# A change to a kernel

A Trainium2 kernel in raw Bass. Each change is traced through the code before it is run; then its result is given, and at the end why.

## The inputs

From the reference program:

~~~python
kernel_name = 'mk_dlrm_tower_d1_rec_r8_8b0d45'
~~~

The reference program's inputs, by name, type and shape:

~~~text
dense_ctx: float32 [2048, 16]
ids: int32 [2048, 39]
tbl_0: float32 [12500, 64]
tbl_1: float32 [125000, 64]
tbl_2: float32 [1000, 64]
tbl_3: float32 [1250, 64]
tbl_4: float32 [125000, 64]
tbl_5: float32 [1000, 64]
tbl_6: float32 [125000, 64]
tbl_7: float32 [1000, 64]
tbl_8: float32 [1000, 64]
tbl_9: float32 [1250, 64]
tbl_10: float32 [1250, 64]
tbl_11: float32 [12500, 64]
tbl_12: float32 [1000, 64]
tbl_13: float32 [12500, 64]
tbl_14: float32 [1000, 64]
tbl_15: float32 [1250, 64]
tbl_16: float32 [1250, 64]
tbl_17: float32 [1250, 64]
tbl_18: float32 [1250, 64]
tbl_19: float32 [1000, 64]
tbl_20: float32 [1000, 64]
tbl_21: float32 [12500, 64]
tbl_22: float32 [1000, 64]
tbl_23: float32 [1000, 64]
tbl_24: float32 [1250, 64]
tbl_25: float32 [12500, 64]
tbl_26: float32 [12500, 64]
tbl_27: float32 [1250, 64]
tbl_28: float32 [1000, 64]
tbl_29: float32 [1000, 64]
tbl_30: float32 [1000, 64]
tbl_31: float32 [12500, 64]
tbl_32: float32 [1000, 64]
tbl_33: float32 [1250, 64]
tbl_34: float32 [1250, 64]
tbl_35: float32 [1000, 64]
tbl_36: float32 [1250, 64]
tbl_37: float32 [1000, 64]
tbl_38: float32 [1000, 64]
W_top1: float32 [272, 512]
b_top1: float32 [512]
W_top2: float32 [512, 256]
b_top2: float32 [256]
W_top3: float32 [256, 1]
L0_rec_p_weight: float32 [4096, 256]
~~~

## The kernel

This version passes the check below.

~~~python
import concourse.bass as bass
from concourse import mybir
from contextlib import ExitStack
BATCH = 2048
EMB = 64
OUTER = 256
HID1 = 512
HID2 = 256
DENSE = 16
P = 128
TILES = BATCH // P
CHUNK_TILES = 4
CHUNKS = TILES // CHUNK_TILES
CB = CHUNK_TILES * P
GATHER_SLOTS = 8
ROWS_P = 125
SMALL_J, MID_J = 8, 10
N_SMALL, N_MID = 16, 4
N_HOT = N_SMALL + N_MID
N_FIRST = 12
SEGMENTS = [(0, N_FIRST, SMALL_J), (N_FIRST, N_SMALL - N_FIRST, SMALL_J), (N_SMALL, N_MID, MID_J)]
BUILT = [0, N_FIRST * SMALL_J, N_SMALL * SMALL_J]
J = [SMALL_J] * N_SMALL + [MID_J] * N_MID
START = [sum(J[:n]) for n in range(N_HOT)]
KT = sum(J)
SLOTS = 4
NARROW = 2
ROTS = EMB // 2
TURN = ROTS // 2
PAIR_TILES = ROTS // 2
PRODS = 3
SPAN = TURN + PAIR_TILES + P
def split_tables(rows):
    small = [f for f, r in enumerate(rows) if r == SMALL_J * ROWS_P][:N_SMALL]
    mid = [f for f, r in enumerate(rows) if r == MID_J * ROWS_P][:N_MID]
    hot = small + mid
    return hot, [f for f in range(len(rows)) if f not in hot]
def tower(nc, dense_t, ids, ids_hot, tables, w1, b1, w2, b2, w3, pair_a, pair_b, eye, turns, row_of, out):
    fp32, bf16, fp16, i32 = mybir.dt.float32, mybir.dt.bfloat16, mybir.dt.float16, mybir.dt.int32
    fp32r = mybir.dt.float32r
    ALU = mybir.AluOpType
    ACT = mybir.ActivationFunctionType
    AX = mybir.AxisListType
    FIELDS = len(tables)
    hot, cold = split_tables([t.shape[0] for t in tables])
    COLD = len(cold)
    FLAT = N_HOT * BATCH // P
    ids_rows = nc.dram_tensor("ids_rows", (N_HOT, BATCH), fp16)
    with ExitStack() as ctx:
        def sb(name, shape, dt):
            return ctx.enter_context(nc.sbuf_tensor(name, shape, dt))
        def ps(name, shape):
            return ctx.enter_context(nc.psum_tensor(name, shape, fp32))
        def sem(name):
            return ctx.enter_context(nc.semaphore(name))
        index = sb("index", [P, GATHER_SLOTS, FIELDS], i32)
        gathered = sb("gathered", [P, GATHER_SLOTS, COLD, EMB], fp32)
        cold_sum = sb("cold_sum", [P, TILES, EMB], fp32)
        ids_raw = sb("ids_raw", [P, FLAT], i32)
        ids_h = sb("ids_h", [P, FLAT], fp16)
        ids_bc = sb("ids_bc", [P, 2, BATCH], fp16)
        eye_sb = sb("eye_sb", [P, P], fp32)
        turn_sb = sb("turn_sb", [P, SPAN + 2 * P], fp32)
        turn_r = sb("turn_r", [P, SPAN + 2 * P], fp32r)
        row_sb = sb("row_sb", [P, SMALL_J + MID_J], fp32)
        stage = sb("stage", [P, 2, MID_J * EMB], fp32)
        halves = sb("halves", [P, 2, MID_J, 2 * EMB], fp32r)
        onehot = sb("onehot", [P, SLOTS, BATCH], fp32r)
        narrow = sb("narrow", [P, NARROW, BATCH], bf16)
        wa = sb("wa", [P, PAIR_TILES + 1, OUTER], fp32)
        late = sb("late", [P, (PAIR_TILES + 1) * OUTER], fp32)
        wb = late[:, :].rearrange("p (k o) -> p k o", k=PAIR_TILES + 1)
        z_sb = late[:, 0:2 * CB].rearrange("p (m b) -> p m b", m=2)
        h1_sb = late[:, 2 * CB:6 * CB].rearrange("p (m b) -> p m b", m=4)
        h2_sb = late[:, 6 * CB:8 * CB].rearrange("p (m b) -> p m b", m=2)
        w_last = sb("w_last", [P, OUTER], fp32r)
        w1_sb = sb("w1_sb", [P, OUTER // P, HID1], fp32)
        w1d_raw = sb("w1d_raw", [DENSE, HID1], fp32)
        w1d_parts = sb("w1d_parts", [DENSE, 2, HID1], fp32r)
        w1d_four = sb("w1d_four", [4 * DENSE, HID1], fp32)
        w1d_sb = sb("w1d_sb", [4 * DENSE, HID1], fp32r)
        w2_sb = sb("w2_sb", [P, HID1 // P, HID2], fp32)
        w3_sb = sb("w3_sb", [P, HID2 // P], fp32)
        b1_sb = sb("b1_sb", [P, HID1 // P], fp32)
        b2_sb = sb("b2_sb", [P, HID2 // P], fp32)
        dense_raw = sb("dense_raw", [4 * DENSE, BATCH], fp32)
        dense_sb = sb("dense_sb", [4 * DENSE, BATCH], fp32r)
        acc_sb = sb("acc_sb", [P, CB], fp32)
        s_rep = sb("s_rep", [P, CB], fp32)
        s_parts = sb("s_parts", [P, CB], fp32r)
        prod = sb("prod", [P, PRODS, CB], fp32)
        prod_last = sb("prod_last", [P, CB], fp32r)
        y_sb = sb("y_sb", [1, BATCH], fp32)
        acc_ps = ps("acc_ps", [P, CHUNKS, CB])
        rot_ps = ps("rot_ps", [P, 2, CB])
        z_ps = ps("z_ps", [P, 2, CB])
        index_landed = [sem(f"index_landed{i}") for i in range(GATHER_SLOTS)]
        ids_landed = sem("ids_landed")
        ids_cast = sem("ids_cast")
        ids_stored = sem("ids_stored")
        ids_bc_landed = [sem(f"ids_bc_landed{i}") for i in range(2)]
        row_landed = sem("row_landed")
        const_landed = sem("const_landed")
        table_landed = [sem(f"table_landed{i}") for i in range(2)]
        pair_w_landed = sem("pair_w_landed")
        dense_landed = sem("dense_landed")
        weight_landed = sem("weight_landed")
        tile_landed = [sem(f"tile_landed{i}") for i in range(GATHER_SLOTS)]
        tiles_begun = sem("tiles_begun")
        slot_free = sem("slot_free")
        high_ready = sem("high_ready")
        low_ready = sem("low_ready")
        direct_ready = sem("direct_ready")
        narrow_ready = sem("narrow_ready")
        wide_ready = sem("wide_ready")
        hot_free = sem("hot_free")
        cold_added = sem("cold_added")
        acc_copied = sem("acc_copied")
        fold_done = sem("fold_done")
        rep_copied = sem("rep_copied")
        s_high_ready = sem("s_high_ready")
        s_parts_ready = sem("s_parts_ready")
        pair_w_ready = sem("pair_w_ready")
        w_last_high = sem("w_last_high")
        dense_high = sem("dense_high")
        w1d_ready = sem("w1d_ready")
        dense_ready = sem("dense_ready")
        w1d_placed = sem("w1d_placed")
        w1d_copied = sem("w1d_copied")
        turns_ready = sem("turns_ready")
        rot_done = sem("rot_done")
        prod_ready = sem("prod_ready")
        last_high = sem("last_high")
        prod_used = sem("prod_used")
        z_copied = sem("z_copied")
        h1_done = sem("h1_done")
        h1_ready = sem("h1_ready")
        h2_done = sem("h2_done")
        h2_ready = sem("h2_ready")
        y_done = sem("y_done")
        y_copied = sem("y_copied")
        out_landed = sem("out_landed")
        STEPS = PAIR_TILES + 1
        block = ctx.enter_context(nc.Block())
        def next_rows(g):
            return SEGMENTS[g + 1][2] if g + 1 < len(SEGMENTS) else None
        @block.sync
        def _(sp):
            ids_tiles = ids.rearrange("(t p) f -> p t f", p=P)
            def load_table(n):
                sp.dma_start(stage[0:ROWS_P, n % 2, 0:J[n] * EMB],
                             tables[hot[n]].rearrange("(p j) e -> p (j e)", j=J[n])).then_inc(table_landed[n % 2], 16)
            def load_ids(n):
                sp.dma_start(ids_bc[:, n % 2, :], bass.AP(ids_rows, n * BATCH, [[0, P], [1, BATCH]]))\
                    .then_inc(ids_bc_landed[n % 2], 16)
            def next_indices(begin, end):
                for t in range(begin, end):
                    sp.wait_ge(tile_landed[t % GATHER_SLOTS], t // GATHER_SLOTS * 16 * COLD)
                    sp.dma_start(index[:, t % GATHER_SLOTS, :], ids_tiles[:, t, :])\
                        .then_inc(index_landed[t % GATHER_SLOTS], 16)
            sp.dma_start(ids_raw[:, :], bass.AP(ids_hot.tensor, 0, [[FLAT, P], [1, FLAT]])).then_inc(ids_landed, 16)
            sp.dma_start(index[:, 0, :], ids_tiles[:, 0, :]).then_inc(index_landed[0], 16)
            load_table(0)
            sp.dma_start(row_sb[:, :], row_of).then_inc(row_landed, 16)
            load_table(1)
            sp.wait_ge(ids_cast, 1)
            sp.dma_start(bass.AP(ids_rows, 0, [[FLAT, P], [1, FLAT]]), ids_h[:, :]).then_inc(ids_stored, 16)
            sp.wait_ge(ids_stored, 16)
            load_ids(0)
            load_ids(1)
            for u in range(1, GATHER_SLOTS):
                sp.dma_start(index[:, u, :], ids_tiles[:, u, :]).then_inc(index_landed[u], 16)
            for n in range(2, N_HOT):
                sp.wait_ge(low_ready, n - 1)
                load_table(n)
                sp.wait_ge(narrow_ready, START[n - 1] // 2)
                load_ids(n)
                if n == 4:
                    sp.dma_start(eye_sb[:, :], eye).then_inc(const_landed, 16)
                    sp.dma_start(turn_sb[:, :], turns).then_inc(const_landed, 16)
                    sp.dma_start(wa[:, :, :], pair_a).then_inc(pair_w_landed, 16)
                if n == 6:
                    sp.dma_start(wb[0:EMB, 0, :], pair_b[0:EMB, 0, :]).then_inc(pair_w_landed, 16)
                    sp.dma_start(wb[:, 1:, :], pair_b[:, 1:, :]).then_inc(pair_w_landed, 16)
                if n == 8:
                    for i in range(4):
                        sp.dma_start(dense_raw[i * DENSE:(i + 1) * DENSE, :], dense_t).then_inc(dense_landed, 16)
                    sp.dma_start(w1d_raw[:, :], w1[OUTER:OUTER + DENSE, :]).then_inc(dense_landed, 16)
                    sp.dma_start(w1_sb[:, :, :], w1[0:OUTER, :].rearrange("(k p) m -> p k m", p=P))\
                        .then_inc(weight_landed, 16)
                    sp.dma_start(w2_sb[:, :, :], w2.rearrange("(k p) m -> p k m", p=P)).then_inc(weight_landed, 16)
                    with nc.allow_non_contiguous_dma(reason="a few hundred single elements"):
                        sp.dma_start(w3_sb[:, :], w3.rearrange("(k p) o -> p (k o)", p=P)).then_inc(weight_landed, 16)
                        sp.dma_start(b1_sb[:, :], b1.rearrange("(k p) -> p k", p=P)).then_inc(weight_landed, 16)
                        sp.dma_start(b2_sb[:, :], b2.rearrange("(k p) -> p k", p=P)).then_inc(weight_landed, 16)
                if n == N_SMALL - 1:
                    next_indices(GATHER_SLOTS, GATHER_SLOTS + CHUNK_TILES)
            sp.wait_ge(w1d_ready, 2)
            for i in range(4):
                sp.dma_start(w1d_four[i * DENSE:(i + 1) * DENSE, :], w1d_parts[:, i % 2, :].bitcast(fp32))\
                    .then_inc(w1d_placed, 16)
            next_indices(GATHER_SLOTS + CHUNK_TILES, TILES)
            sp.wait_ge(y_copied, CHUNKS)
            sp.dma_start(out.rearrange("b o -> o b"), y_sb[:, :]).then_inc(out_landed, 16)
            sp.wait_ge(out_landed, 16)
        @block.gpsimd
        def _(pool):
            with pool.Fori(0, TILES // GATHER_SLOTS) as turn:
                for u in range(GATHER_SLOTS):
                    pool.wait_ge(index_landed[u], (turn + 1) * 16)
                    pool.wait_ge(slot_free, turn * GATHER_SLOTS + u + 1)
                    pool.sem_inc(tiles_begun, 1)
                    for g, f in enumerate(cold):
                        nc.gpsimd.indirect_dma_start(
                            out=gathered[:, u, g, :], out_offset=None, in_=tables[f],
                            in_offset=bass.IndirectOffsetOnAxis(ap=index[:, u, f:f + 1], axis=0),
                        ).then_inc(tile_landed[u], 16)
        def rows_of(h, j):
            return (stage[0:ROWS_P, h, 0:j * EMB].rearrange("p (j e) -> p j e", e=EMB),
                    halves[0:ROWS_P, h, 0:j, 0:EMB], halves[0:ROWS_P, h, 0:j, EMB:2 * EMB])
        @block.scalar
        def _(act):
            act.sem_inc(wide_ready, NARROW)
            def high(h, j):
                rows, hi, _ = rows_of(h, j)
                nc.scalar.activation(hi, rows, ACT.Copy).then_inc(high_ready, 1)
            def pair(g, m, behind):
                first, _, j_count = SEGMENTS[g]
                for h in range(2):
                    for j in range(j_count):
                        q = h * j_count + j
                        if j == j_count // 2 and (h == 0 or behind):
                            act.wait_ge(table_landed[1 - h], m * 16 + (first // 2 + 1 + h) * 16)
                            act.wait_ge(hot_free, m * (2 * j_count) + (BUILT[g] + h * j_count + SLOTS))
                            high(1 - h, behind if h else j_count)
                        if j % 2:
                            act.wait_ge(narrow_ready, m * j_count + (BUILT[g] // 2 + q // 2 + 1))
                            act.wait_ge(hot_free, m * (2 * j_count) + (BUILT[g] + q + 1))
                            nc.scalar.activation(onehot[0:ROWS_P, q % SLOTS, :], narrow[0:ROWS_P, q // 2 % NARROW, :],
                                                 ACT.Copy).then_inc(wide_ready, 1)
            act.wait_ge(table_landed[0], 16)
            high(0, J[0])
            for g, (_, n, j) in enumerate(SEGMENTS):
                with act.Fori(0, n // 2 - 1) as m:
                    pair(g, m, j)
                pair(g, n // 2 - 1, next_rows(g))
            act.wait_ge(weight_landed, 16 * 5)
            def relu(layer, sb_out, bank, bias, done, ready, count):
                act.wait_ge(done, count)
                nc.scalar.activation(sb_out, bank, ACT.Relu, bias=bias).then_inc(ready, 1)
            def hidden2(c, m):
                relu(2, h2_sb[:, m, :], z_ps[:, m, :], b2_sb[:, m:m + 1], h2_done, h2_ready, 2 * c + m + 1)
            def output(c):
                act.wait_ge(y_done, c + 1)
                nc.scalar.activation(y_sb[:, c * CB:(c + 1) * CB], acc_ps[0:1, c, :], ACT.Copy).then_inc(y_copied, 1)
            for c in range(CHUNKS):
                act.wait_ge(cold_added, c + 1)
                nc.scalar.activation(acc_sb[:, :], acc_ps[:, c, :], ACT.Copy).then_inc(acc_copied, 1)
                if c:
                    hidden2(c - 1, 0)
                act.wait_ge(fold_done, 2 * c + 1)
                nc.scalar.activation(s_rep[:, :], rot_ps[:, 0, :], ACT.Copy).then_inc(rep_copied, 1)
                if c:
                    hidden2(c - 1, 1)
                    output(c - 1)
                act.wait_ge(prod_used, (c + 1) * STEPS)
                for m in range(2):
                    nc.scalar.activation(z_sb[:, m, :], z_ps[:, m, :], ACT.Copy).then_inc(z_copied, 1)
                for m in range(4):
                    relu(1, h1_sb[:, m, :], (rot_ps, z_ps)[m // 2][:, m % 2, :], b1_sb[:, m:m + 1],
                         h1_done, h1_ready, 4 * c + m + 1)
            hidden2(CHUNKS - 1, 0)
            hidden2(CHUNKS - 1, 1)
            output(CHUNKS - 1)
        @block.vector
        def _(dve):
            dve.sem_inc(slot_free, GATHER_SLOTS)
            dve.wait_ge(ids_landed, 16)
            nc.vector.tensor_copy(ids_h[:, :], ids_raw[:, :]).then_inc(ids_cast, 1)
            dve.wait_ge(row_landed, 16)
            def low(h, j):
                rows, hi, lo = rows_of(h, j)
                nc.vector.tensor_tensor(lo, rows, hi.bitcast(fp32), ALU.subtract).then_inc(low_ready, 1)
            def pair(g, m, behind):
                first, _, j_count = SEGMENTS[g]
                for h in range(2):
                    dve.wait_ge(ids_bc_landed[h], m * 16 + (first // 2 + 1) * 16)
                    for j in range(j_count):
                        q = h * j_count + j
                        column = (j_count - SMALL_J) * SMALL_J // 2 + j
                        if j % 2:
                            dve.wait_ge(wide_ready, m * j_count + (BUILT[g] // 2 + q // 2 + 1))
                            target, ready = narrow[0:ROWS_P, q // 2 % NARROW, :], narrow_ready
                        else:
                            dve.wait_ge(hot_free, m * (2 * j_count) + (BUILT[g] + q + 1))
                            target, ready = onehot[0:ROWS_P, q % SLOTS, :], direct_ready
                        nc.vector.tensor_scalar(target, ids_bc[0:ROWS_P, h, :], row_sb[0:ROWS_P, column:column + 1],
                                                None, ALU.is_equal).then_inc(ready, 1)
                        if j == j_count - 1 and (h == 0 or behind):
                            dve.wait_ge(high_ready, m * 2 + (first + h + 2))
                            low(1 - h, behind if h else j_count)
            def sum_tile(t):
                slot = t % GATHER_SLOTS
                dve.wait_ge(tile_landed[slot], (t // GATHER_SLOTS + 1) * 16 * COLD)
                nc.vector.tensor_reduce(cold_sum[:, t, :], gathered[:, slot, :, :].rearrange("p g e -> p e g"),
                                        AX.X, ALU.add).then_inc(slot_free, 1)
            dve.wait_ge(high_ready, 1)
            low(0, J[0])
            for g, (_, n, j) in enumerate(SEGMENTS):
                with dve.Fori(0, n // 2 - 1) as m:
                    pair(g, m, j)
                pair(g, n // 2 - 1, next_rows(g))
                if g == 0:
                    for t in range(CHUNK_TILES):
                        sum_tile(t)
                if g == 1:
                    dve.wait_ge(dense_landed, 16 * 5)
                    nc.vector.tensor_copy(w1d_parts[:, 0, :], w1d_raw[:, :]).then_inc(w1d_ready, 1)
                    dve.wait_ge(w1d_ready, 1)
                    nc.vector.tensor_tensor(w1d_parts[:, 1, :], w1d_raw[:, :], w1d_parts[:, 0, :].bitcast(fp32),
                                            ALU.subtract).then_inc(w1d_ready, 1)
            def pair_weights(k):
                rows = P if k else EMB
                nc.vector.tensor_tensor(wa[0:rows, k, :], wa[0:rows, k, :], wb[0:rows, k, :], ALU.add)\
                    .then_inc(pair_w_ready, 1)
            BETWEEN = [PAIR_TILES // 4 + 3 * u for u in range(CHUNK_TILES)]
            def products(c):
                dve.wait_ge(fold_done, 2 * c + 2)
                nc.vector.tensor_copy(s_parts[:, :], rot_ps[:, 1, :]).then_inc(s_high_ready, 1)
                dve.wait_ge(s_high_ready, c + 1)
                nc.vector.tensor_tensor(s_parts[EMB:P, :], rot_ps[EMB:P, 1, :], s_parts[EMB:P, :].bitcast(fp32),
                                        ALU.subtract).then_inc(s_parts_ready, 1)
                dve.wait_ge(rep_copied, c + 1)
                for k in range(STEPS):
                    n = c * STEPS + k
                    if c == 0:
                        pair_weights(k)
                    dve.wait_ge(rot_done, n + 1)
                    if n >= PRODS:
                        dve.wait_ge(prod_used, n + 1 - PRODS)
                    nc.vector.tensor_tensor(prod[:, n % PRODS, :], rot_ps[:, k % 2, :], s_rep[:, :], ALU.mult)\
                        .then_inc(prod_ready, 1)
                    if c == 0 and k in BETWEEN:
                        sum_tile(CHUNK_TILES + BETWEEN.index(k))
                last = prod[:, (c * STEPS + PAIR_TILES) % PRODS, :]
                dve.wait_ge(prod_ready, (c + 1) * STEPS)
                nc.vector.tensor_copy(prod_last[:, :], last).then_inc(last_high, 1)
                dve.wait_ge(last_high, 2 * c + 1)
                nc.vector.tensor_tensor(prod_last[EMB:P, :], last[EMB:P, :], prod_last[EMB:P, :].bitcast(fp32),
                                        ALU.subtract).then_inc(last_high, 1)
                if c == 0:
                    dve.wait_ge(pair_w_ready, STEPS)
                    nc.vector.tensor_copy(w_last[:, :], wa[:, PAIR_TILES, :]).then_inc(w_last_high, 1)
                    dve.wait_ge(w_last_high, 1)
                    for at in (ROTS, 3 * ROTS):
                        part = w_last[at:at + ROTS, :]
                        nc.vector.tensor_tensor(part, wa[at:at + ROTS, PAIR_TILES, :], part.bitcast(fp32),
                                                ALU.subtract).then_inc(w_last_high, 1)
            dve.wait_ge(const_landed, 16 * 2)
            nc.vector.tensor_copy(turn_r[:, :], turn_sb[:, :]).then_inc(turns_ready, 1)
            dve.wait_ge(pair_w_landed, 16 * 3)
            for c in range(CHUNKS):
                products(c)
                if c == 0:
                    nc.vector.tensor_copy(dense_sb[:, :], dense_raw[:, :]).then_inc(dense_high, 1)
                    dve.wait_ge(dense_high, 1)
                    nc.vector.tensor_tensor(dense_sb[2 * DENSE:4 * DENSE, :], dense_raw[2 * DENSE:4 * DENSE, :],
                                            dense_sb[2 * DENSE:4 * DENSE, :].bitcast(fp32), ALU.subtract)\
                        .then_inc(dense_ready, 1)
                    dve.wait_ge(w1d_placed, 16 * 4)
                    nc.vector.tensor_copy(w1d_sb[:, :], w1d_four[:, :]).then_inc(w1d_copied, 1)
                elif c + 1 < CHUNKS:
                    for u in range(CHUNK_TILES):
                        sum_tile((c + 1) * CHUNK_TILES + u)
        @block.tensor
        def _(pe):
            pe.sem_inc(hot_free, SLOTS)
            def pair(g, m):
                first, _, j_count = SEGMENTS[g]
                for h in range(2):
                    pe.wait_ge(low_ready, m * 2 + (first + h + 1))
                    for j in range(j_count):
                        q = h * j_count + j
                        if j % 2:
                            pe.wait_ge(wide_ready, m * j_count + (BUILT[g] // 2 + q // 2 + 1 + NARROW))
                        else:
                            pe.wait_ge(direct_ready, m * j_count + (BUILT[g] // 2 + q // 2 + 1))
                        for c in range(CHUNKS):
                            last = nc.tensor.matmul(acc_ps[:, c, :], halves[0:ROWS_P, h, j, :],
                                                    onehot[0:ROWS_P, q % SLOTS, c * CB:(c + 1) * CB],
                                                    start=isinstance(m, int) and g == 0 and q == 0, stop=False,
                                                    skip_group_check=True)
                        last.then_inc(hot_free, 1)
            for g, (_, n, _) in enumerate(SEGMENTS):
                if g == 0:
                    pair(0, 0)
                with pe.Fori(1 if g == 0 else 0, n // 2) as m:
                    pair(g, m)
            def add_cold(c):
                pe.wait_ge(slot_free, GATHER_SLOTS + (c + 1) * CHUNK_TILES)
                for u in range(CHUNK_TILES):
                    last = nc.tensor.matmul(acc_ps[0:EMB, c, u * P:(u + 1) * P], cold_sum[:, c * CHUNK_TILES + u, :],
                                            eye_sb[:, :], start=False, stop=u == CHUNK_TILES - 1, skip_group_check=True)
                last.then_inc(cold_added, 1)
            def fold(c):
                pe.wait_ge(acc_copied, c + 1)
                for bank, at in ((0, SPAN), (1, 0)):
                    nc.tensor.matmul(rot_ps[:, bank, :], turn_sb[:, at:at + P], acc_sb[:, :], start=True, stop=True)\
                        .then_inc(fold_done, 1)
            def rotate(k):
                at = TURN + k if k < PAIR_TILES else SPAN + P
                nc.tensor.matmul(rot_ps[:, k % 2, :], turn_r[:, at:at + P], s_parts[:, :],
                                 start=True, stop=True).then_inc(rot_done, 1)
            def hidden1(c):
                for m in range(4):
                    bank = (rot_ps, z_ps)[m // 2][:, m % 2, :]
                    if m == 2:
                        pe.wait_ge(z_copied, 2 * c + 2)
                    nc.tensor.matmul(bank, w1d_sb[:, m * P:(m + 1) * P], dense_sb[:, c * CB:(c + 1) * CB],
                                     start=True, stop=False)
                    for k in range(2):
                        pe.wait_ge(z_copied, 2 * c + k + 1)
                        last = nc.tensor.matmul(bank, w1_sb[:, k, m * P:(m + 1) * P], z_sb[:, k, :],
                                                start=False, stop=k == 1)
                    last.then_inc(h1_done, 1)
            def hidden2(c, m):
                for k in range(4):
                    pe.wait_ge(h1_ready, 4 * c + max(k + 1, 3 + m))
                    last = nc.tensor.matmul(z_ps[:, m, :], w2_sb[:, k, m * P:(m + 1) * P], h1_sb[:, k, :],
                                            start=k == 0, stop=k == 3)
                last.then_inc(h2_done, 1)
            def output(c):
                for k in range(2):
                    pe.wait_ge(h2_ready, 2 * c + k + 1)
                    last = nc.tensor.matmul(acc_ps[0:1, c, :], w3_sb[:, k:k + 1], h2_sb[:, k, :],
                                            start=k == 0, stop=k == 1)
                last.then_inc(y_done, 1)
            pe.wait_ge(const_landed, 16 * 2)
            for c in range(CHUNKS):
                add_cold(c)
                if c:
                    hidden2(c - 1, 0)
                fold(c)
                if c:
                    hidden2(c - 1, 1)
                pe.wait_ge(s_parts_ready, c + 1)
                pe.wait_ge(rep_copied, c + 1)
                if c == 0:
                    pe.wait_ge(turns_ready, 1)
                rotate(0)
                rotate(1)
                if c:
                    output(c - 1)
                for k in range(STEPS):
                    n = c * STEPS + k
                    if c == 0:
                        pe.wait_ge(pair_w_ready, k + 1)
                    pe.wait_ge(prod_ready, n + 1)
                    if k == PAIR_TILES:
                        pe.wait_ge(last_high, 2 * c + 2)
                        if c == 0:
                            pe.wait_ge(w_last_high, 3)
                    for m in range(2):
                        columns = slice(m * P, (m + 1) * P)
                        if k < PAIR_TILES:
                            last = nc.tensor.matmul(z_ps[:, m, :], wa[:, k, columns], prod[:, n % PRODS, :],
                                                    start=k == 0, stop=False)
                        else:
                            last = nc.tensor.matmul(z_ps[:, m, :], w_last[:, columns], prod_last[:, :],
                                                    start=False, stop=True)
                    last.then_inc(prod_used, 1)
                    if k + 2 < STEPS:
                        rotate(k + 2)
                if c == 0:
                    pe.wait_ge(weight_landed, 16 * 5)
                    pe.wait_ge(w1d_copied, 1)
                    pe.wait_ge(dense_ready, 1)
                hidden1(c)
            hidden2(CHUNKS - 1, 0)
            hidden2(CHUNKS - 1, 1)
            output(CHUNKS - 1)
_FIELDS = 39
_TABLES = [f"tbl_{f}" for f in range(_FIELDS)]
_PLAIN = ["ids"] + _TABLES + ["W_top1", "b_top1", "W_top2", "b_top2", "W_top3"]
def pair_order():
    import numpy as np
    lane = np.arange(EMB)[:, None]
    k = np.arange(PAIR_TILES)[None, :]
    first_i, second_i = lane + 0 * k, (lane + TURN) % EMB + 0 * k
    i = np.concatenate([first_i, second_i])
    j = np.concatenate([first_i + TURN + k, second_i + k]) % EMB
    last = np.arange(ROTS)
    last_i = np.concatenate([last, last, (last + TURN) % ROTS, (last + TURN) % ROTS])[:, None]
    return np.concatenate([i, last_i], axis=1), np.concatenate([j, last_i + ROTS], axis=1)
def kernel(**inputs):
    import numpy as np
    import concourse.bacc as bacc
    from concourse.bass_utils import run_bass_kernel_spmd
    arrays = {f"in_{name}": np.ascontiguousarray(inputs[name]) for name in _PLAIN}
    hot, _ = split_tables([inputs[t].shape[0] for t in _TABLES])
    arrays["in_dense_t"] = np.ascontiguousarray(np.asarray(inputs["dense_ctx"]).T)
    arrays["in_ids_hot"] = np.ascontiguousarray(np.asarray(inputs["ids"]).T[hot])
    i, j = pair_order()
    pair_w = np.asarray(inputs["L0_rec_p_weight"])
    arrays["in_pair_a"] = np.ascontiguousarray(pair_w[i * EMB + j])
    arrays["in_pair_b"] = np.ascontiguousarray(pair_w[j * EMB + i])
    arrays["in_eye"] = np.eye(P, dtype=np.float32)
    half = np.arange(EMB)
    takes = np.concatenate([np.arange(SPAN), half, half + TURN, half + ROTS, half + TURN + ROTS])
    arrays["in_turns"] = (np.arange(P)[:, None] % EMB == takes[None, :] % EMB).astype(np.float32)
    lane = np.arange(P)[:, None]
    arrays["in_row_of"] = np.concatenate(
        [lane * rows + np.arange(rows)[None, :] for rows in (SMALL_J, MID_J)], axis=1).astype(np.float32)
    nc = bacc.Bacc("TRN2", target_bir_lowering=False, num_devices=1)
    ap = {name: nc.dram_tensor(name, a.shape, mybir.dt.from_np(a.dtype), kind="ExternalInput").ap()
          for name, a in arrays.items()}
    y = nc.dram_tensor("y", (BATCH, 1), mybir.dt.float32, kind="ExternalOutput").ap()
    tower(nc, ap["in_dense_t"], ap["in_ids"], ap["in_ids_hot"], [ap[f"in_{t}"] for t in _TABLES], ap["in_W_top1"],
          ap["in_b_top1"], ap["in_W_top2"], ap["in_b_top2"], ap["in_W_top3"], ap["in_pair_a"], ap["in_pair_b"],
          ap["in_eye"], ap["in_turns"], ap["in_row_of"], y)
    return run_bass_kernel_spmd(nc, [arrays], core_ids=[0]).results[0]["y"]
~~~

## The check

Each version is built for the chip and then run in the instruction-level simulator with its race detector on. The run must end, and the outputs must be finite and agree with the reference within bounds. A version can fail by a data race, a semaphore race, a deadlock, NaN or inf, wrong values, a read of memory that it has not written, or a refusal by the build. The simulator fills memory that was never written with NaN and refuses most reads of bytes that still belong to an earlier tile. The race detector takes semaphore waits and drains, with what follows from them, as order. Queue order serves between TensorE's matmuls and transposes, except in the row-tile case below; on another engine it does not order a compute instruction's write after an earlier compute instruction's read, whatever the distance. It also counts as data races, when nothing orders them, two engines on one PSUM bank and 32-partition quadrant, reads included; two matmuls from different row tiles of one tiling mode into one bank and quadrant; and two Pool instructions in which different Q7 cores both read or both write the same 16 partitions, the cores being counted from each operand's start partition. A wait on an engine's compute instruction covers its earlier compute instructions. Most reads of SBUF or PSUM bytes last written under another tensor's name are refused, padding included.

## Change 1, to the kernel above

~~~diff
--- before.py
+++ after.py
@@ -29,13 +29,13 @@
 TURN = ROTS // 2
 PAIR_TILES = ROTS // 2
 PRODS = 3
-SPAN = TURN + PAIR_TILES + P
+SPAN = PAIR_TILES + P
 def split_tables(rows):
     small = [f for f, r in enumerate(rows) if r == SMALL_J * ROWS_P][:N_SMALL]
     mid = [f for f, r in enumerate(rows) if r == MID_J * ROWS_P][:N_MID]
     hot = small + mid
     return hot, [f for f in range(len(rows)) if f not in hot]
-def tower(nc, dense_t, ids, ids_hot, tables, w1, b1, w2, b2, w3, pair_a, pair_b, eye, turns, row_of, out):
+def tower(nc, dense_t, ids, ids_hot, tables, w1, b1, w2, b2, w3, pair_a, pair_b, eye, fold_of, turns, row_of, out):
     fp32, bf16, fp16, i32 = mybir.dt.float32, mybir.dt.bfloat16, mybir.dt.float16, mybir.dt.int32
     fp32r = mybir.dt.float32r
     ALU = mybir.AluOpType
@@ -60,8 +60,9 @@
         ids_h = sb("ids_h", [P, FLAT], fp16)
         ids_bc = sb("ids_bc", [P, 2, BATCH], fp16)
         eye_sb = sb("eye_sb", [P, P], fp32)
-        turn_sb = sb("turn_sb", [P, SPAN + 2 * P], fp32)
-        turn_r = sb("turn_r", [P, SPAN + 2 * P], fp32r)
+        fold_sb = sb("fold_sb", [P, P], fp32)
+        turn_sb = sb("turn_sb", [P, SPAN + P], fp32)
+        turn_r = sb("turn_r", [P, SPAN + P], fp32r)
         row_sb = sb("row_sb", [P, SMALL_J + MID_J], fp32)
         stage = sb("stage", [P, 2, MID_J * EMB], fp32)
         halves = sb("halves", [P, 2, MID_J, 2 * EMB], fp32r)
@@ -73,6 +74,7 @@
         z_sb = late[:, 0:2 * CB].rearrange("p (m b) -> p m b", m=2)
         h1_sb = late[:, 2 * CB:6 * CB].rearrange("p (m b) -> p m b", m=4)
         h2_sb = late[:, 6 * CB:8 * CB].rearrange("p (m b) -> p m b", m=2)
+        w_sum = sb("w_sum", [P, OUTER], fp32)
         w_last = sb("w_last", [P, OUTER], fp32r)
         w1_sb = sb("w1_sb", [P, OUTER // P, HID1], fp32)
         w1d_raw = sb("w1d_raw", [DENSE, HID1], fp32)
@@ -121,7 +123,7 @@
         s_high_ready = sem("s_high_ready")
         s_parts_ready = sem("s_parts_ready")
         pair_w_ready = sem("pair_w_ready")
-        w_last_high = sem("w_last_high")
+        w_last_ready = sem("w_last_ready")
         dense_high = sem("dense_high")
         w1d_ready = sem("w1d_ready")
         dense_ready = sem("dense_ready")
@@ -177,6 +179,7 @@
                 load_ids(n)
                 if n == 4:
                     sp.dma_start(eye_sb[:, :], eye).then_inc(const_landed, 16)
+                    sp.dma_start(fold_sb[:, :], fold_of).then_inc(const_landed, 16)
                     sp.dma_start(turn_sb[:, :], turns).then_inc(const_landed, 16)
                     sp.dma_start(wa[:, :, :], pair_a).then_inc(pair_w_landed, 16)
                 if n == 6:
@@ -258,8 +261,8 @@
                 nc.scalar.activation(acc_sb[:, :], acc_ps[:, c, :], ACT.Copy).then_inc(acc_copied, 1)
                 if c:
                     hidden2(c - 1, 0)
-                act.wait_ge(fold_done, 2 * c + 1)
-                nc.scalar.activation(s_rep[:, :], rot_ps[:, 0, :], ACT.Copy).then_inc(rep_copied, 1)
+                act.wait_ge(fold_done, c + 1)
+                nc.scalar.activation(s_rep[:, :], rot_ps[:, 1, :], ACT.Copy).then_inc(rep_copied, 1)
                 if c:
                     hidden2(c - 1, 1)
                     output(c - 1)
@@ -287,6 +290,9 @@
                     dve.wait_ge(ids_bc_landed[h], m * 16 + (first // 2 + 1) * 16)
                     for j in range(j_count):
                         q = h * j_count + j
+                        if j == j_count - 1 and (h == 0 or behind):
+                            dve.wait_ge(high_ready, m * 2 + (first + h + 2))
+                            low(1 - h, behind if h else j_count)
                         column = (j_count - SMALL_J) * SMALL_J // 2 + j
                         if j % 2:
                             dve.wait_ge(wide_ready, m * j_count + (BUILT[g] // 2 + q // 2 + 1))
@@ -296,9 +302,6 @@
                             target, ready = onehot[0:ROWS_P, q % SLOTS, :], direct_ready
                         nc.vector.tensor_scalar(target, ids_bc[0:ROWS_P, h, :], row_sb[0:ROWS_P, column:column + 1],
                                                 None, ALU.is_equal).then_inc(ready, 1)
-                        if j == j_count - 1 and (h == 0 or behind):
-                            dve.wait_ge(high_ready, m * 2 + (first + h + 2))
-                            low(1 - h, behind if h else j_count)
             def sum_tile(t):
                 slot = t % GATHER_SLOTS
                 dve.wait_ge(tile_landed[slot], (t // GATHER_SLOTS + 1) * 16 * COLD)
@@ -323,23 +326,34 @@
                 rows = P if k else EMB
                 nc.vector.tensor_tensor(wa[0:rows, k, :], wa[0:rows, k, :], wb[0:rows, k, :], ALU.add)\
                     .then_inc(pair_w_ready, 1)
+            def last_weights():
+                nc.vector.tensor_tensor(w_sum[:, :], wa[:, PAIR_TILES, :], wb[:, PAIR_TILES, :], ALU.add)\
+                    .then_inc(w_last_ready, 1)
+                dve.wait_ge(w_last_ready, 1)
+                nc.vector.tensor_copy(w_last[:, :], w_sum[:, :]).then_inc(w_last_ready, 1)
+                dve.wait_ge(w_last_ready, 2)
+                for at in (ROTS, 3 * ROTS):
+                    part = w_last[at:at + ROTS, :]
+                    nc.vector.tensor_tensor(part, w_sum[at:at + ROTS, :], part.bitcast(fp32), ALU.subtract)\
+                        .then_inc(w_last_ready, 1)
             BETWEEN = [PAIR_TILES // 4 + 3 * u for u in range(CHUNK_TILES)]
             def products(c):
-                dve.wait_ge(fold_done, 2 * c + 2)
-                nc.vector.tensor_copy(s_parts[:, :], rot_ps[:, 1, :]).then_inc(s_high_ready, 1)
+                dve.wait_ge(rep_copied, c + 1)
+                nc.vector.tensor_copy(s_parts[:, :], s_rep[:, :]).then_inc(s_high_ready, 1)
                 dve.wait_ge(s_high_ready, c + 1)
-                nc.vector.tensor_tensor(s_parts[EMB:P, :], rot_ps[EMB:P, 1, :], s_parts[EMB:P, :].bitcast(fp32),
+                nc.vector.tensor_tensor(s_parts[EMB:P, :], s_rep[EMB:P, :], s_parts[EMB:P, :].bitcast(fp32),
                                         ALU.subtract).then_inc(s_parts_ready, 1)
-                dve.wait_ge(rep_copied, c + 1)
                 for k in range(STEPS):
                     n = c * STEPS + k
-                    if c == 0:
+                    if c == 0 and k < PAIR_TILES:
                         pair_weights(k)
                     dve.wait_ge(rot_done, n + 1)
                     if n >= PRODS:
                         dve.wait_ge(prod_used, n + 1 - PRODS)
                     nc.vector.tensor_tensor(prod[:, n % PRODS, :], rot_ps[:, k % 2, :], s_rep[:, :], ALU.mult)\
                         .then_inc(prod_ready, 1)
+                    if c == 0 and k == 2:
+                        last_weights()
                     if c == 0 and k in BETWEEN:
                         sum_tile(CHUNK_TILES + BETWEEN.index(k))
                 last = prod[:, (c * STEPS + PAIR_TILES) % PRODS, :]
@@ -348,15 +362,7 @@
                 dve.wait_ge(last_high, 2 * c + 1)
                 nc.vector.tensor_tensor(prod_last[EMB:P, :], last[EMB:P, :], prod_last[EMB:P, :].bitcast(fp32),
                                         ALU.subtract).then_inc(last_high, 1)
-                if c == 0:
-                    dve.wait_ge(pair_w_ready, STEPS)
-                    nc.vector.tensor_copy(w_last[:, :], wa[:, PAIR_TILES, :]).then_inc(w_last_high, 1)
-                    dve.wait_ge(w_last_high, 1)
-                    for at in (ROTS, 3 * ROTS):
-                        part = w_last[at:at + ROTS, :]
-                        nc.vector.tensor_tensor(part, wa[at:at + ROTS, PAIR_TILES, :], part.bitcast(fp32),
-                                                ALU.subtract).then_inc(w_last_high, 1)
-            dve.wait_ge(const_landed, 16 * 2)
+            dve.wait_ge(const_landed, 16 * 3)
             nc.vector.tensor_copy(turn_r[:, :], turn_sb[:, :]).then_inc(turns_ready, 1)
             dve.wait_ge(pair_w_landed, 16 * 3)
             for c in range(CHUNKS):
@@ -404,11 +410,10 @@
                 last.then_inc(cold_added, 1)
             def fold(c):
                 pe.wait_ge(acc_copied, c + 1)
-                for bank, at in ((0, SPAN), (1, 0)):
-                    nc.tensor.matmul(rot_ps[:, bank, :], turn_sb[:, at:at + P], acc_sb[:, :], start=True, stop=True)\
-                        .then_inc(fold_done, 1)
+                nc.tensor.matmul(rot_ps[:, 1, :], fold_sb[:, :], acc_sb[:, :], start=True, stop=True)\
+                    .then_inc(fold_done, 1)
             def rotate(k):
-                at = TURN + k if k < PAIR_TILES else SPAN + P
+                at = k if k < PAIR_TILES else SPAN
                 nc.tensor.matmul(rot_ps[:, k % 2, :], turn_r[:, at:at + P], s_parts[:, :],
                                  start=True, stop=True).then_inc(rot_done, 1)
             def hidden1(c):
@@ -435,7 +440,7 @@
                     last = nc.tensor.matmul(acc_ps[0:1, c, :], w3_sb[:, k:k + 1], h2_sb[:, k, :],
                                             start=k == 0, stop=k == 1)
                 last.then_inc(y_done, 1)
-            pe.wait_ge(const_landed, 16 * 2)
+            pe.wait_ge(const_landed, 16 * 3)
             for c in range(CHUNKS):
                 add_cold(c)
                 if c:
@@ -444,7 +449,6 @@
                 if c:
                     hidden2(c - 1, 1)
                 pe.wait_ge(s_parts_ready, c + 1)
-                pe.wait_ge(rep_copied, c + 1)
                 if c == 0:
                     pe.wait_ge(turns_ready, 1)
                 rotate(0)
@@ -453,13 +457,13 @@
                     output(c - 1)
                 for k in range(STEPS):
                     n = c * STEPS + k
-                    if c == 0:
+                    if c == 0 and k < PAIR_TILES:
                         pe.wait_ge(pair_w_ready, k + 1)
                     pe.wait_ge(prod_ready, n + 1)
                     if k == PAIR_TILES:
                         pe.wait_ge(last_high, 2 * c + 2)
                         if c == 0:
-                            pe.wait_ge(w_last_high, 3)
+                            pe.wait_ge(w_last_ready, 4)
                     for m in range(2):
                         columns = slice(m * P, (m + 1) * P)
                         if k < PAIR_TILES:
@@ -506,8 +510,10 @@
     arrays["in_pair_b"] = np.ascontiguousarray(pair_w[j * EMB + i])
     arrays["in_eye"] = np.eye(P, dtype=np.float32)
     half = np.arange(EMB)
-    takes = np.concatenate([np.arange(SPAN), half, half + TURN, half + ROTS, half + TURN + ROTS])
-    arrays["in_turns"] = (np.arange(P)[:, None] % EMB == takes[None, :] % EMB).astype(np.float32)
+    rep = np.concatenate([half, half + TURN])
+    arrays["in_fold"] = (np.arange(P)[:, None] % EMB == rep[None, :] % EMB).astype(np.float32)
+    takes = np.concatenate([np.arange(SPAN) + TURN, rep + ROTS])
+    arrays["in_turns"] = (rep[:, None] % EMB == takes[None, :] % EMB).astype(np.float32)
     lane = np.arange(P)[:, None]
     arrays["in_row_of"] = np.concatenate(
         [lane * rows + np.arange(rows)[None, :] for rows in (SMALL_J, MID_J)], axis=1).astype(np.float32)
@@ -517,5 +523,5 @@
     y = nc.dram_tensor("y", (BATCH, 1), mybir.dt.float32, kind="ExternalOutput").ap()
     tower(nc, ap["in_dense_t"], ap["in_ids"], ap["in_ids_hot"], [ap[f"in_{t}"] for t in _TABLES], ap["in_W_top1"],
           ap["in_b_top1"], ap["in_W_top2"], ap["in_b_top2"], ap["in_W_top3"], ap["in_pair_a"], ap["in_pair_b"],
-          ap["in_eye"], ap["in_turns"], ap["in_row_of"], y)
+          ap["in_eye"], ap["in_fold"], ap["in_turns"], ap["in_row_of"], y)
     return run_bass_kernel_spmd(nc, [arrays], core_ids=[0]).results[0]["y"]
~~~

### Trace

1. The hunks in order.
- `SPAN` goes from 160 to 144; `tower` gains `fold_of`.
- New `fold_sb` [128,128] fp32; `turn_sb` and `turn_r` go from 416 to 272 columns.
- New `w_sum` [128,256] fp32; `w_last_high` becomes `w_last_ready`.
- SP: a third DMA on `const_landed`.
- ACT: waits `fold_done >= c + 1` and copies `rot_ps` bank 1 into `s_rep`.
- DVE `pair`: `low` moves in front of the last `is_equal`.
- DVE: new `last_weights()` at `k == 2`; `s_parts` is built from `s_rep`; `pair_weights` only for `k < 16`; the old `w_last` block goes; `const_landed` wait is 48.
- PE: one fold matmul into bank 1; `rotate` offsets change; `const_landed` 48; the `rep_copied` wait goes; `pair_w_ready` only for `k < 16`; `w_last_ready >= 4`.
- Host: new `in_fold`, new `in_turns`.

2. Space and constants. Growth per partition is 512 + 1024 − 2 × 576 = 384 bytes, which is small. `const_landed` gets three DMAs, total 48, and both waits name 48. `rotate` reads columns k..k+128 (k = 15: 15..143) and 144..272, inside 272. `takes` has 144 + 128 = 272 entries.

3. Fold values. `in_fold[p, q]` is 1 where `p % 64 == rep[q] % 64`. Old bank 0 used columns `half, half + TURN`, the same matrix. So `s_rep[q] = S[rep[q] % 64]` as before, with S the sum of the two halves of `acc_sb`.

4. Rotation values. Does `s_parts` still add up to S? `tensor_copy` puts high(S[p]) in rows 0..63 and high(S[(p − 64 + 16) % 64]) in rows 64..127. The subtract turns rows 64..127 into low(S[(p − 64 + 16) % 64]). `in_turns[p, col]` is 1 where `rep[p] % 64 == takes[col] % 64`. For a wanted index t, row t of the top half matches and gives high(S[t]); in the bottom half the row with `(r + 16) % 64 == t` matches and gives low(S[t]). The sum is S[t]. For k < 16, output lane q takes `q + k + 16`, as the old `at = TURN + k` did. For k = 16 it takes `rep + ROTS`, the old `half + ROTS, half + TURN + ROTS`. The values are unchanged.

5. `rot_ps` bank 1, the write by `fold(c)`. Earlier readers are DVE's product at k = 15 of chunk c − 1 and ACT's relu m = 1. PE waited `prod_ready` up to `c * STEPS`. `hidden2(c - 1, 0)` waits `h1_ready >= 4(c−1) + 3` or more before `fold(c)`, covering relu m = 1. `fold_done` now rises once per chunk: 1, 2, 3, 4, matching ACT's `c + 1`. No other wait on it remains.

6. The removed `pe.wait_ge(rep_copied, c + 1)`. Can `rotate(1)` overwrite bank 1 while ACT copies it? PE waits `s_parts_ready >= c + 1`. That increment sits on the subtract, behind `dve.wait_ge(rep_copied, c + 1)` at the head of `products`. The chain orders ACT's read before both rotations. `rotate(0)` writes bank 0, last read by relu m = 0 of chunk c − 1, covered by the `h1_ready` waits in `hidden2`. DVE no longer reads bank 1 before `rot_done`, so ACT is its only reader there.

7. `s_rep` and `s_parts` reuse. ACT's write of `s_rep` for chunk c follows `act.wait_ge(prod_used, c * STEPS)`, which follows PE's wait on the last `prod_ready` of c − 1; that covers DVE's earlier reads. DVE's write of `s_parts` follows `rot_done >= c * STEPS`, waited at k = 16 of c − 1, and its own subtract of c − 1 lies before PE's `s_parts_ready` wait and hence before `rot_done`. The subtract now has two SBUF inputs, both starting at partition 64, the same quadrant, which the Trainium skill, VectorE: DVE Perf Modes, requires.

8. `last_weights`. `wa` and `wb` slice 16 are written by the `pair_w_landed` DMAs (`wb[:, 1:, :]` covers all 128 rows), waited at 48 before `products`. The add writes all of `w_sum` (count 1), the wait at 1 precedes the copy (count 2), the wait at 2 precedes two subtracts on rows 32..63 and 96..127 (counts 3, 4). The subtracts touch disjoint partitions, with inputs on equal start partitions. PE waits 4, the total, where the old total was 3. Nothing reads `wa[:, 16, :]` on PE, since k = 16 uses `w_last`. `pair_w_ready` reaches 16, and PE's highest wait is 16.

9. `wb` aliases `late`. Its readers must finish before ACT writes `z_sb`. ACT waits `prod_used >= 17`, behind `w_last_ready >= 4` and `prod_ready >= 17`. Slice 16 is columns 4096..4352, beyond `h2_sb`, which ends at 8 × 512 = 4096.

10. Moved `low`, deadlock question. First trip, g = 0, m = 0, h = 0, j = 7: DVE waits `high_ready >= 2` before building row 7. ACT issues that `high` at j = 4 after `hot_free >= 4`, already met by the initial `SLOTS`, and after its j = 3 copy, which needs `narrow_ready >= 2` from DVE's j = 3. For h = 1: `hot_free >= 12` means rows 0..7 consumed, needing nothing from row 15. Segment 2, j = 9: `high` comes at j = 5, before ACT's j = 5 copy, and depends on DVE's j = 3. No cycle forms. The last pair with `behind` None skips `low` at h = 1 as before. `low` writes `halves[1 - h]` behind `high_ready`, which carries ACT's `hot_free` wait on PE's reads.

11. Moved `low`, what SP inherits. In trip n SP runs `sp.wait_ge(low_ready, n - 1)`, `load_table(n)`, `sp.wait_ge(narrow_ready, START[n - 1] // 2)`, `load_ids(n)`. `load_ids(n)` overwrites `ids_bc[n % 2]`, read by table n − 2. For n = 2: `START[1] // 2 = 4`, the increment of table 0's j = 7 `is_equal`, its last read; it covers the earlier DVE reads. For n = 17: `START[16] // 2 = 64`, table 15's last. For n = 19: `START[18] = 148`, 74, table 17's last. This wait does not lean on `low`. `load_table(n)` overwrites `stage[n % 2]`, read by `high` and `low` of table n − 2; `low_ready >= n − 1` is that `low`, which follows its `high`.

12. Moved `low`, what PE inherits. Before the change, `low_ready >= first + h + 1` also covered the previous table's last `is_equal`. That instruction writes `narrow`, read by ACT after `narrow_ready` and reaching PE through `wide_ready`; both waits remain. Its own guard, the `wide_ready` wait, still stands directly before it. `low` and the neighbouring `is_equal` share no bytes.

13. The new `turn_r` copy still follows `const_landed` and precedes `turns_ready`; `fold_sb` is fp32 against fp32 `acc_sb`, as `turn_sb` was.

14. Weighing. No step led to a fault. The riskiest new access is `rotate(1)` writing `rot_ps` bank 1 after ACT's copy without PE's own `rep_copied` wait; `dve.wait_ge(rep_copied, c + 1)` followed by `pe.wait_ge(s_parts_ready, c + 1)` closes it. The counts 48, 4, 16 and `c + 1` match their increments, and the index tables give the same values. The version should pass.

Verdict before the run: it passes the check (chance of passing: 88 in 100).

### Result

The version passed the check.

## Why change 1 passed

A near version failed with a data race:

~~~text
PsumBankConflict: PSUM bank conflict (core 0): Activation READ(rot_ps) and the earlier DVE READ(rot_ps) both use PSUM bank 5, partitions 0-31, and nothing orders them: the earlier instruction is DVE instruction #197 and engine Activation is only synchronized with DVE instructions through #195.
Prior Instruction I-1361 : DVE TensorCopy wait:S[fold_done]>=1 out=[dt.float32r@s_parts_set:[[512, 128], [1, 512]]] in=[dt.float32@rot_ps_set+512:[[1024, 128], [1, 512]]]  update:S[s_high_ready]++1
[cut]
~~~

From that version to this one:

~~~diff
--- before.py
+++ after.py
@@ -339,10 +339,9 @@
             BETWEEN = [PAIR_TILES // 4 + 3 * u for u in range(CHUNK_TILES)]
             def products(c):
-                dve.wait_ge(fold_done, c + 1)
-                nc.vector.tensor_copy(s_parts[:, :], rot_ps[:, 1, :]).then_inc(s_high_ready, 1)
+                dve.wait_ge(rep_copied, c + 1)
+                nc.vector.tensor_copy(s_parts[:, :], s_rep[:, :]).then_inc(s_high_ready, 1)
                 dve.wait_ge(s_high_ready, c + 1)
-                nc.vector.tensor_tensor(s_parts[EMB:P, :], rot_ps[EMB:P, 1, :], s_parts[EMB:P, :].bitcast(fp32),
+                nc.vector.tensor_tensor(s_parts[EMB:P, :], s_rep[EMB:P, :], s_parts[EMB:P, :].bitcast(fp32),
                                         ALU.subtract).then_inc(s_parts_ready, 1)
-                dve.wait_ge(rep_copied, c + 1)
                 for k in range(STEPS):
                     n = c * STEPS + k
@@ -454,5 +453,4 @@
                     pe.wait_ge(turns_ready, 1)
                 rotate(0)
-                pe.wait_ge(rep_copied, c + 1)
                 rotate(1)
                 if c:
~~~

The change cut the fold to one matmul, into `rot_ps[:, 1, :]`. In the earlier kernel the fold filled two banks, ACT copied `rot_ps[:, 0, :]` and DVE read `rot_ps[:, 1, :]`, so the two readers never shared a bank. With one bank, that separation is gone.

The near version kept DVE's `tensor_copy(s_parts[:, :], rot_ps[:, 1, :])` behind `fold_done`, the same count that releases ACT's copy into `s_rep`. Nothing ordered the two. The message names the pair: an Activation READ and a DVE READ of `rot_ps` in PSUM bank 5, partitions 0-31, the DVE one being I-1361, the TensorCopy with `wait:S[fold_done]>=1` into `s_parts`.

The rule: two engines on one bank and 32-partition quadrant collide, reads against reads included. The check states it, and the Trainium skill, PSUM — Partial Sum Buffer, reports it measured on trn2, with error status and wrong data for the readers.

This version has DVE run `dve.wait_ge(rep_copied, c + 1)` and then read `s_rep` in SBUF, so ACT is the only reader of the fold result. The same wait lets PE's `rep_copied` wait go: `s_parts_ready` is incremented behind it, and PE waits on that before `rotate(1)` overwrites the bank. The pass is a simulator result; the chip is not run.

The trace in hindsight. Step 6 decided it: it followed `rep_copied` to `s_parts_ready` to the rotations, and noted that DVE no longer reads bank 1 before `rot_done`, leaving ACT alone on it. That closing remark is the point on which the near version failed; step 14 ranked PE's overwrite as the riskiest access and did not name the read-against-read conflict. No step rested on left-out lines. The pass settles, for the simulator, the index tables of steps 3 and 4 and the absence of a cycle from the moved `low` in step 10.

To carry over. When a change merges two PSUM results into one bank, list every engine that reads that bank after the producing matmul: readers on two engines released by the same semaphore, when nothing else orders them, collide on a bank and quadrant, so let one wait on the other or read the SBUF copy.
